# A change to a kernel

A Trainium2 kernel in raw Bass. Each change is traced through the code before it is run; then its result is given, and at the end why.

## The inputs

From the reference program:

~~~python
kernel_name = 'mk_macaron_d1_jaxref_r8_15e8fd'
_drawn_inputs = setup_inputs
def setup_inputs(seed: int=0):
    np.random.seed(seed)
    _w = jnp.asarray
    def _L0_attn_setup():
        import jax, jax.numpy as jnp
        import numpy as np
        D_MODEL = 128
        N_HEADS = 16
        WINDOW = 32
        SEQ = 512
        BATCH = 1
        NEG_INF = -1e+30
        key = jax.random.key(seed)
        ks = jax.random.split(key, 5)
        scale = 0.02
        inp = {'x': jax.random.normal(ks[0], (BATCH, SEQ, D_MODEL), jnp.float32)}
        for i, name in enumerate(['Wq', 'Wk', 'Wv', 'Wo']):
            inp[name] = jax.random.normal(ks[1 + i], (D_MODEL, D_MODEL), jnp.float32) * scale
        for name in ['bq', 'bk', 'bv', 'bo']:
            inp[name] = jnp.zeros((D_MODEL,), jnp.float32)
        return inp
    _L0_attn_in = _L0_attn_setup()
    def _L0_ffn_setup():
        import jax, jax.numpy as jnp
        import numpy as np
        D_MODEL = 128
        D_FF = 512
        NUM_EXPERTS = 8
        key = jax.random.key(seed)
        ks = jax.random.split(key, 8)
        scale_in = 1.0 / np.sqrt(D_MODEL)
        scale_ff = 1.0 / np.sqrt(D_FF)
        x = jax.random.normal(ks[0], (4, 256, D_MODEL), dtype=jnp.float32)
        gate_w = jax.random.uniform(ks[1], (NUM_EXPERTS, D_MODEL), jnp.float32, -scale_in, scale_in)
        gate_b = jax.random.uniform(ks[2], (NUM_EXPERTS,), jnp.float32, -scale_in, scale_in)
        expert_bias = jnp.zeros((NUM_EXPERTS,), dtype=jnp.float32)
        w1 = jax.random.uniform(ks[3], (NUM_EXPERTS, D_MODEL, D_FF), jnp.float32, -scale_in, scale_in)
        b1 = jax.random.uniform(ks[4], (NUM_EXPERTS, D_FF), jnp.float32, -scale_in, scale_in)
        w2 = jax.random.uniform(ks[5], (NUM_EXPERTS, D_FF, D_MODEL), jnp.float32, -scale_ff, scale_ff)
        b2 = jax.random.uniform(ks[6], (NUM_EXPERTS, D_MODEL), jnp.float32, -scale_ff, scale_ff)
        return {'x': x, 'gate_w': gate_w, 'gate_b': gate_b, 'expert_bias': expert_bias, 'w1': w1, 'b1': b1, 'w2': w2, 'b2': b2}
    _L0_ffn_in = _L0_ffn_setup()
    _d = {'L0_attn_x': _L0_attn_in['x'], 'L0_attn_Wq': _L0_attn_in['Wq'], 'L0_attn_bq': _L0_attn_in['bq'], 'L0_attn_Wk': _L0_attn_in['Wk'], 'L0_attn_bk': _L0_attn_in['bk'], 'L0_attn_Wv': _L0_attn_in['Wv'], 'L0_attn_bv': _L0_attn_in['bv'], 'L0_attn_Wo': _L0_attn_in['Wo'], 'L0_attn_bo': _L0_attn_in['bo'], 'L0_ffn_gate_w': _L0_ffn_in['gate_w'], 'L0_ffn_gate_b': _L0_ffn_in['gate_b'], 'L0_ffn_expert_bias': _L0_ffn_in['expert_bias'], 'L0_ffn_w1': _L0_ffn_in['w1'], 'L0_ffn_b1': _L0_ffn_in['b1'], 'L0_ffn_w2': _L0_ffn_in['w2'], 'L0_ffn_b2': _L0_ffn_in['b2']}
    _x0 = _d['L0_attn_x']
    _d['L0_attn_x'] = jax.random.normal(jax.random.fold_in(jax.random.key(seed), 1), (16, 256, 128), dtype=_x0.dtype)
    del _x0
    return _d
def setup_inputs(seed=0):
    import zlib
    import numpy as np
    out = dict(_drawn_inputs(seed))
    spreads = {'L0_attn_bq': (0.0, 0.8),
     'L0_attn_bk': (0.0, 0.8),
     'L0_attn_bv': (0.0, 0.301),
     'L0_attn_bo': (0.0, 0.1),
     'L0_ffn_expert_bias': (0.0, 0.1)}
    factors = {'L0_attn_Wq': 8.0, 'L0_attn_Wk': 8.0, 'L0_attn_Wv': 3.79}
    for name, (base, spread) in spreads.items():
        noise = np.random.default_rng([zlib.crc32(name.encode()), seed]).standard_normal(out[name].shape)
        drawn = base * np.exp(spread * noise) if base else spread * noise
        out[name] = jnp.asarray(drawn.astype(out[name].dtype))
    for name, factor in factors.items():
        out[name] = (out[name] * factor).astype(out[name].dtype)
    return out
~~~

## The kernel

This version passes the check below. Parts that the changes do not touch are left out, as marked.

~~~python
from contextlib import ExitStack
import numpy as np
import concourse.bass as bass
from concourse import mybir
F32 = mybir.dt.float32
BF16 = mybir.dt.bfloat16
I32 = mybir.dt.int32
ALU = mybir.AluOpType
ACT = mybir.ActivationFunctionType
AX = mybir.AxisListType
P = 128
BATCH, SEQ, D = 16, 256, 128
HEADS, HD, WINDOW = 16, 8, 32
EXPERTS, DFF = 8, 512
# ... lines 15 to 17 left out
TILES = TOKENS // P
HALF_TILES = TILES // 2
HALF_TOKENS = TOKENS // 2
GROUP = 4
GATES0 = TILES // GROUP
def gates(I):
    return (I + 1) * GATES0 // 2 if I < 2 else GATES0 + (I - 1) * BATCH // 2
FTILES = (HALF_TOKENS + EXPERTS * (P - 1)) // P
FLOOPS, FREST = divmod(FTILES, 4)
assert FREST == 3
EBITS = 3
EDIGITS = 24 // EBITS
EWORDS = -(-FTILES // EDIGITS)
FC = DFF // P
QB = 32
# ... lines 33 to 45 stand in the diff
def constants():
    c = np.zeros((P, N_CONSTS), np.float32)
    def put(name, a):
        at, n = CONSTS[name]
        c[:, at:at + n] = np.broadcast_to(a, (P, n))
    p = np.arange(P)
    q, k = (p % QB)[:, None], np.arange(2 * QB)[None, :]
    allowed = np.where(k < QB, k > q, k - QB <= q)
    block = np.where(allowed, 0.0, NEG)
    no_previous = np.where(allowed & (k >= QB), 0.0, NEG)
    put("ident", np.eye(P))
# ... lines 57 to 63 stand in the diff
    put("tile_steps", (P * np.arange(HALF_TILES))[None, :])
    put("earlier_expert", (e[None, :] < e[:, None]).reshape(1, -1))
    put("tile_number", np.arange(EWORDS * EDIGITS)[None, :])
    put("digit", (float(EXPERTS) ** np.arange(EDIGITS))[None, :])
# ... lines 68 to 72 left out
def wait(eng, sem, value):
    if isinstance(value, int) and value <= 0:
        return
    eng.wait_ge(sem, value)
# ... lines 77 to 90 left out
        top = self.words[1:]
# ... lines 92 to 105 left out
        self.eng, self.sem, self.base, self.k = eng, sem, 0, 0
    def then(self, ins):
        self.k += 1
        ins.then_inc(self.sem, 1)
        self.eng.wait_ge(self.sem, self.base + self.k)
# ... lines 111 to 115 left out
def macaron(nc, x, Wq, bq, Wk, bk, Wv, bv, Wo, bo, gate_w, gate_b, expert_bias, w1, b1, w2, b2, consts, ids, out):
    with ExitStack() as ctx:
        def sb(name, shape, dt=F32):
            return ctx.enter_context(nc.sbuf_tensor(name, shape, dt))
        def sem(name):
            return ctx.enter_context(nc.semaphore(name))
        X = sb("X", [P, TILES, D])
        XN = sb("XN", [P, TILES, D])
# ... lines 124 to 128 left out
        WQ, WK, WV, WO = (sb(n, [P, D]) for n in ("WQ", "WK", "WV", "WO"))
        BQKV = sb("BQKV", [P, 3])
# ... lines 131 to 133 left out
        C = sb("C", [P, N_CONSTS])
        def const(name):
# ... lines 136 to 144 stand in the diff
        GN = sb("GN", [P, 2, GROUP, D])
        GT = sb("GT", [P, 2, GROUP * D])
        L = sb("L", [P, TILES, EXPERTS])
        L0 = sb("L0", [P, GROUP, EXPERTS])
# ... lines 149 to 176 left out
        ys = sb("ys", [P, 4, D])
        IDS = sb("IDS", [P, (HALF_TILES + FTILES) * ID_RUN], I32)
        token_of = sb("token_of", [P, FTILES, ID_RUN], I32)
# ... lines 180 to 198 stand in the diff
        ids_d = nc.dram_tensor("sorted_ids", [FTILES * P, ID_RUN], I32, kind="Internal").ap()
        y_d = nc.dram_tensor("y_by_token", [HALF_TOKENS + FTILES * P, D], F32, kind="Internal").ap()
        x_loaded = [sem(f"x_loaded{g}") for g in range(4)]
        w_gate = sem("w_gate_loaded")
        w_attention = sem("w_attention_loaded")
# ... lines 204 to 208 left out
        const_ready = sem("const_ready")
        bufs_zeroed = sem("bufs_zeroed")
        dve_step = sem("dve_step")
        norm_waits = sem("norm_waits")
# ... lines 213 to 216 left out
        x_mid = sem("x_after_ffn")
# ... lines 218 to 220 left out
        gn_ready = sem("gn_ready")
        gx_full = sem("gx_full")
        gt_ready = sem("gt_ready")
        gl_full = sem("gl_full")
        gl_done = sem("gl_done")
# ... lines 226 to 248 left out
        an_ready = sem("an_ready")
        at_full = sem("at_full")
        at_ready = sem("at_ready")
        qk_full = sem("qk_full")
        qk_ready = sem("qk_ready")
# ... lines 254 to 263 stand in the diff
        o_read = sem("o_read")
        N_GATE, N_ATTENTION = 5, 7
# ... lines 266 to 273 left out
        def store_out(eng, q):
            eng.wait_ge(dve_phase, 5 + q)
            o_t = out.rearrange("b s d -> (b s) d").rearrange("(t p) d -> p t d", p=P)
            eng.dma_start(o_t[:, 4 * q:4 * q + 4, :], X[:, 4 * q:4 * q + 4, :]).then_inc(out_stored, 16)
        @block.sync
        def _(sp):
# ... lines 280 to 303 left out
            def store(I, j, s):
                if I == 3:
                    return
                sp.wait_ge(y_ready, done(I * FTILES + j))
                sp.dma_start(ys_d[I % 2][bass.ds(j * P, P), :], ys[:, s, :]).then_inc(y_stored[s], 16)
            def begin_ffn(I):
                if I == 2:
                    for q in range(4):
                        sp.wait_ge(gathered[0][q], 64)
                if I == 3:
                    for s in range(4):
                        sp.wait_ge(y_scattered[s], ID_SCATTERS)
                    sp.dma_start(token_of[:], ids_d.rearrange("(j p) w -> p j w", p=P)).then_inc(token_of_loaded, 16)
                sp.wait_ge(scattered[I], 16 * HALF_TILES)
# ... lines 318 to 323 stand in the diff
                    for s in range(4):
                        load(I, i * 4 + 4 + s, s)
                        store(I, i * 4 + s, s)
                for j in range(FTILES - FREST - 4, FTILES):
                    if j + 4 < FTILES:
                        load(I, j + 4, j % 4)
                    if j == FTILES - 2 and I in (0, 2):
# ... lines 331 to 336 stand in the diff
            for s in range(4):
                sp.wait_ge(y_scattered[s], ID_SCATTERS + transfers(1, s, 4, 0))
            for q in range(4):
                rows = slice(q * 4 * P, (q + 1) * 4 * P)
                sp.dma_start(YG[:, HALF_TILES + 4 * q:HALF_TILES + 4 * q + 4, :],
                             y_d[rows, :].rearrange("(t p) d -> p t d", p=P)).then_inc(y_back[q], 16)
            sp.wait_ge(out_stored, 16 * 8)
        @block.gpsimd
# ... lines 345 to 360 stand in the diff
                        out=xs_d[I % 2], out_offset=bass.IndirectOffsetOnAxis(ap=slot[I][:, t:t + 1], axis=0),
                        in_=XN[:, (I % 2) * HALF_TILES + t, :], in_offset=None).then_inc(scattered[I], 16)
# ... lines 363 to 370 left out
            def rsqrt(first, n, norm):
                tiles = slice(first, first + n)
                pool.wait_ge(mv_ready, norm + 1)
                chain.then(pool.tensor_tensor(var_eps[:, tiles], mv[:, tiles, 1], eps[:, tiles], ALU.add))
                return pool.tensor_tensor(rstd[:, tiles], var_eps[:, tiles], minus_half[:, tiles], ALU.pow)
            def normalised(dst, b, k):
                pool.sem_inc(pool_waits, 1)
                chain.then(pool.tensor_tensor(dst, x_of(b), mv[:, k:k + 2, 0:1].broadcast_to([P, 2, D]), ALU.subtract))
                return pool.tensor_tensor(dst, dst, rstd[:, k:k + 2].unsqueeze(2).broadcast_to([P, 2, D]), ALU.mult)
            def x_of(b):
# ... lines 381 to 400 stand in the diff
                                       ALU.add).then_inc(bo_added, 1)
            for h in range(2):
# ... lines 403 to 410 stand in the diff
                        for q in range(4):
                            pool.wait_ge(gathered[I][q], 64)
                if b == FIRST_STEP:
# ... lines 414 to 436 left out
        def _(act):
# ... lines 438 to 444 left out
            def gate_turned(G, s, tile, n, bank):
                act.wait_ge(gn_ready, G + 1)
                nc.scalar.copy(XN[:, bass.ds(tile, n), :], GN[:, s, 0:n, :])
                act.wait_ge(gx_full, G + 1)
                act.wait_ge(gl_full, AHEAD + G - 1)
                nc.scalar.copy(GT[:, s, 0:n * D], PS[:, bank, 0:n * D]).then_inc(gt_ready, 1)
            def ffn(I):
# ... lines 452 to 488 left out
                relu(j + 2, 0, e.next(2))
                act.sem_inc(act_phase, 1)
# ... lines 491 to 539 stand in the diff
                gate_turned(G, G % 2, G * GROUP, GROUP, GATE_X_B[G % 2])
            act.wait_ge(w_ffn, 64)
            nc.scalar.mul(B2[:], B2[:], 0.5).then_inc(b2_halved, 1)
            act.sem_inc(act_phase, 1)
# ... lines 544 to 549 stand in the diff
            ffn(3)
# ... lines 551 to 553 left out
        def _(dve):
            chain = Chain(dve, dve_step)
            e = Experts(dve, "dve")
            for c in (w1_ready, hb_ready, y_ready, gl_done):
                dve.sem_inc(c, AHEAD)
            for s in range(4):
                dve.sem_inc(y_stored[s], 16)
            def prepare_constants():
                def repeated(name, n):
                    return const(name).unsqueeze(1).broadcast_to([P, n, 2 * QB])
# ... lines 564 to 574 stand in the diff
                dve.sem_inc(norm_waits, 1)
                for t in range(k, k + n):
                    last = nc.vector.bn_aggr(mv[:, t, :], stats[:, t, :])
                return last
            def tile_statistics(tile, k):
                return nc.vector.bn_stats(stats[:, k, :], X[:, bass.ds(tile, 1), :].rearrange("p o d -> p (o d)"))
            def half_statistics(h):
                for t in range(HALF_TILES):
                    tile = h * HALF_TILES + t
                    if tile % (TILES // 4) == 0:
                        dve.wait_ge(x_loaded[tile // (TILES // 4)], 16)
                        dve.sem_inc(norm_waits, 1)
                    last = nc.vector.bn_stats(stats[:, tile, :], X[:, tile, :])
                chain.then(last)
                statistics(h * HALF_TILES, HALF_TILES).then_inc(mv_ready, 1)
            def gate_norm(G):
                dve.wait_ge(gt_ready, AHEAD + G - 1)
                for t in range(GROUP):
                    tile = G * GROUP + t
# ... lines 594 to 603 stand in the diff
                                        ALU.add).then_inc(gl_done, 1)
            def route(I, meanwhile=lambda: None):
                shape = [P, HALF_TILES, EXPERTS]
                logits = L[:, (I % 2) * HALF_TILES:(I % 2 + 1) * HALF_TILES, :]
                dve.wait_ge(gl_done, AHEAD + gates(I))
# ... lines 609 to 635 left out
                    r_ge[:], const("tile_number").unsqueeze(2).broadcast_to([P, EWORDS * EDIGITS, EXPERTS]),
# ... lines 637 to 688 left out
                add_b2(j + 2, 2, FLOOPS, e.next(2))
# ... lines 690 to 753 stand in the diff
            def ffn_ahead(I):
                def ahead():
                    dve.sem_inc(dve_phase, 1)
                    begin_ffn(I)
                return ahead
            for h in range(2):
                dve.wait_ge(rstd_ready, h + 1)
                first, end = h * GATES0 // 2, (h + 1) * GATES0 // 2
                gate_norm(first)
                gate_norm(first + 1)
                for G in range(first, end):
                    if G + 2 < end:
                        gate_norm(G + 2)
                    dve.wait_ge(gl_done, AHEAD + G)
# ... lines 768 to 786 left out
            def first_half():
                for q in range(4):
                    dve.wait_ge(gathered[2][q], 64)
                    add_ffn(4 * q, 4).then_inc(dve_phase, 1)
            ffn(3, first_half)
            for q in range(4):
                dve.wait_ge(y_back[q], 16)
                add_ffn(HALF_TILES + 4 * q, 4).then_inc(dve_phase, 1)
        @block.tensor
        def _(pe):
            for c in (xt_full, ha_full, hb_full, y_full, gl_full):
# ... lines 798 to 812 stand in the diff
                pe.wait_ge(oh_ready, I + 1)
                pe.wait_ge(gl_done, AHEAD + gates(I))
# ... lines 815 to 818 left out
                for k in range(HALF_TILES):
                    last = mm(PS[:, BANK_DVE, P:P + EXPERTS], ones_b[:], oh[:, k * EXPERTS:(k + 1) * EXPERTS],
                              start=False, stop=(k == HALF_TILES - 1))
                last.then_inc(rank_full, 1)
            def ffn(I):
# ... lines 824 to 836 left out
                def down(j, s):
# ... lines 838 to 841 left out
                    for c in range(FC):
                        last = mm(PS[:, Y_B[s], 0:D], hT[:, s, c, :], w2s[:, s, c, :],
# ... lines 844 to 860 left out
                down(j + 2, 0)
# ... lines 862 to 952 stand in the diff
                first, end = h * GATES0 // 2, (h + 1) * GATES0 // 2
                for G in range(first, end + 1):
                    if G < end:
                        pe.wait_ge(gt_ready, AHEAD + G - 1)
                        gate_turn(G, G % 2, GROUP, GATE_X_B[G % 2])
                    if G > first:
                        pe.wait_ge(gl_done, AHEAD + G - 2)
# ... lines 960 to 969 left out
            def after_loop():
# ... lines 971 to 976 stand in the diff
            pe.wait_ge(act_phase, 4)
# ... lines 978 to 985 stand in the diff
def attention_schedule(eng, step, chain=None, steps=0, before=lambda b: None, after_loop=lambda: None,
                       after=lambda b: None, first=FIRST_STEP):
# ... lines 988 to 995 left out
    with eng.Fori(0, count) as i:
        if chain:
            chain.enter(i, 2 * steps)
        for s in range(2):
            step(i * 2 + (LOOP[0] + s), s, lambda k: True)
        if chain:
            chain.leave(count)
# ... lines 1003 to 1009 stand in the diff
        "L0_ffn_b1", "L0_ffn_w2", "L0_ffn_b2"]
# ... lines 1011 to 1028 left out
~~~

## The check

Each version is built for the chip and then run in the instruction-level simulator with its race detector on. The run must end, and the outputs must be finite and agree with the reference within bounds. A version can fail by a data race, a semaphore race, a deadlock, NaN or inf, wrong values, a read of memory that it has not written, or a refusal by the build. The simulator fills memory that was never written with NaN and refuses most reads of bytes that still belong to an earlier tile.

## Change 1, to the kernel above

~~~diff
--- before.py
+++ after.py
@@ -33,13 +33,15 @@
 NQB = SEQ // QB
 G4 = HEADS // 4
 KPAD = QB + SEQ
+VW = QB + 4
 SCALE = float(HD) ** -0.5
 AHEAD = 4
 CONSTS = {}
 _at = 0
-for _name, _n in (("ident", P), ("mask", 2 * QB), ("mask_first", 2 * QB), ("head_col", 4), ("head_row_bd", P),
+for _name, _n in (("ident", P), ("mask", 2 * QB), ("mask_first", 2 * QB), ("head_col", 4),
                   ("before", P), ("rank_down", EXPERTS), ("tile_steps", HALF_TILES),
-                  ("earlier_expert", EXPERTS * EXPERTS), ("tile_number", EWORDS * EDIGITS), ("digit", EDIGITS)):
+                  ("earlier_expert", EXPERTS * EXPERTS), ("tile_number", EWORDS * EDIGITS), ("digit", EDIGITS),
+                  ("repeated", P), ("previous", QB), ("quarter_col", 4)):
     CONSTS[_name] = (_at, _n)
     _at += _n
 N_CONSTS = _at
@@ -57,7 +59,9 @@
     put("mask", block)
     put("mask_first", no_previous)
     put("head_col", (p[:, None] // HD) % 4 == np.arange(4)[None, :])
-    put("head_row_bd", (p[None, :] // HD) % 4 == p[:, None] // QB)
+    put("repeated", p[None, :] % QB == (p % QB)[:, None])
+    put("previous", (p % QB)[:, None] > np.arange(QB)[None, :])
+    put("quarter_col", (p // QB)[:, None] == np.arange(4)[None, :])
     put("before", p[:, None] < p[None, :])
     e = np.arange(EXPERTS)
     put("rank_down", (EXPERTS - e)[None, :])
@@ -136,9 +140,8 @@
             at, n = CONSTS[name]
             return C[:, at:at + n]
         ident = const("ident")
-        ident_b = sb("ident_b", [P, P], BF16)
-        mask_b = sb("mask_b", [P, 512], BF16)
-        mask_first_b = sb("mask_first_b", [P, 512], BF16)
+        repeated_b = sb("repeated_b", [P, P], BF16)
+        mask_b = sb("mask_b", [P, NQB * 2 * QB], BF16)
         before_b = sb("before_b", [P, P], BF16)
         ones_b = sb("ones_b", [P, P], BF16)
         BQM = sb("BQM", [P, 4])
@@ -180,19 +183,22 @@
         zeros = sb("zeros", [P, D])
         AN = sb("AN", [P, 2, 2, D])
         AT = sb("AT", [P, 2, SEQ])
-        QH = sb("QH", [P, 2, 4, SEQ])
-        KG = sb("KG", [P, 2, G4, KPAD])
-        VB = sb("VB", [P, 2, NQB, P])
-        top = sb("top", [P, 2, 16])
-        E = sb("E", [P, 2, 16 * 2 * QB])
-        PT = sb("PT", [P, 2, (NQB + 1) * 256])
-        rden = sb("rden", [P, SEQ])
-        ON = sb("ON", [P, SEQ])
+        QH = sb("QH", [P, 2, NQB, 4 * QB])
+        KS = sb("KS", [P, 2, KPAD])
+        WVX = sb("WVX", [P, 4, 3, QB])
+        VB = sb("VB", [P, 2, NQB * 2 * G4, VW])
+        top = sb("top", [P, G4 * NQB])
+        E = sb("E", [P, 2, G4 * NQB, QB])
+        PT = sb("PT", [P, 2, G4 * NQB, QB])
+        PU = sb("PU", [P, 2, G4 * NQB, QB])
+        rden = sb("rden", [P, 2 * G4, 4])
+        ON = sb("ON", [P, 2, D])
         OT = sb("OT", [P, SEQ])
         PS = ctx.enter_context(nc.psum_tensor("PS", [P, 8, 512], F32))
         BANK_ACT, BANK_DVE = 6, 7
         GATE_X_B, GATE_L_B = (BANK_ACT, 0), (BANK_DVE, 1)
-        ND = (4, 5)
+        TURN_B, QK_B, V_B, O_B = 4, 5, 6, 7
+        LOGITS_AT = 2 * G4 * VW
         XT_B, HA_B, HB_B, Y_B = (0, 1), (2, 3), (4, 5), (6, 7)
         xs_d = [nc.dram_tensor(f"sorted_x{h}", [FTILES * P, D], F32, kind="Internal").ap() for h in range(2)]
         ys_d = [nc.dram_tensor(f"sorted_y{h}", [FTILES * P, D], F32, kind="Internal").ap() for h in range(2)]
@@ -254,10 +260,16 @@
         v_full = sem("v_full")
         v_ready = sem("v_ready")
         s_full = sem("scores_full")
+        s_half = sem("scores_of_previous_copied")
+        s_read = sem("scores_packed")
         s_ready = sem("scores_ready")
         e_ready = sem("exp_ready")
         pt_ready = sem("probs_turned")
+        pu_ready = sem("probs_of_previous")
         pv_full = sem("pv_full")
+        ot_full = sem("ot_full")
+        xn_copied = sem("xn_copied")
+        weights_turned = sem("value_weights_ready")
         on_ready = sem("normalised_ready")
         ot_ready = sem("ot_ready")
         o_full = sem("o_full")
@@ -318,6 +330,11 @@
                 sp.wait_ge(xt_full, done(I * FTILES - 1))
                 for s in range(4):
                     load(I, s, s)
+            def keep_normed():
+                with sp.Fori(0, BATCH // 2) as i:
+                    for s in range(2):
+                        sp.wait_ge(gn_ready, i * 2 + (GATES0 + s + 1))
+                        sp.dma_start(XN[:, bass.ds(i * 4 + 2 * s, 2), :], GN[:, s, 0:2]).then_inc(xn_copied, 16)
             begin_ffn(0)
             for I in range(4):
                 with sp.Fori(0, FLOOPS - 1) as i:
@@ -331,6 +348,7 @@
                         begin_ffn(I + 1)
                     store(I, j, j % 4)
                 if I == 1:
+                    keep_normed()
                     begin_ffn(2)
             for q in range(4):
                 store_out(sp, q)
@@ -345,16 +363,20 @@
         def _(pool):
             pool.memset(zeros[:], 0.0).then_inc(zeros_ready, 1)
             chain = Chain(pool, pool_step)
+            pool.sem_inc(xn_copied, 16 * AHEAD)
             pool.memset(ones_b[:], 1.0)
             pool.memset(eps[:], EPS)
             chain.then(pool.memset(minus_half[:], -0.5))
             pool.memset(VB[:], 0.0)
-            pool.memset(KG[:], 0.0).then_inc(bufs_zeroed, 1)
+            pool.memset(KS[:], 0.0).then_inc(bufs_zeroed, 1)
             def spread(k, n):
                 return range(HALF_TILES * k // n, HALF_TILES * (k + 1) // n)
             def scatter(I, tiles):
                 pool.wait_ge(slots_ready, I + 1)
-                pool.wait_ge(gt_ready, AHEAD + gates(I))
+                if I < 2:
+                    pool.wait_ge(gt_ready, AHEAD + gates(I))
+                else:
+                    pool.wait_ge(xn_copied, 16 * (AHEAD + gates(I) - GATES0))
                 pool.wait_ge(pads_zeroed[I % 2], 16)
                 for t in tiles:
                     pool.indirect_dma_start(
@@ -381,20 +403,27 @@
                 return X[:, bass.ds(b * 2, 2), :]
             def add_ffn(b):
                 pool.tensor_tensor(x_of(b), x_of(b), YG[:, bass.ds(b * 2, 2), :], ALU.add).then_inc(x_mid, 1)
+            def mask_previous(b, s):
+                pool.wait_ge(pt_ready, b + 1)
+                wait(pool, pv_full, b - 1)
+                pool.tensor_tensor(PU[:, s], PT[:, s], const("previous").unsqueeze(1).broadcast_to([P, G4 * NQB, QB]),
+                                   ALU.mult).then_inc(pu_ready, 1)
             def step(b, s, have):
-                if have(3) and not (isinstance(b, int) and b < 0):
-                    add_ffn(b + 3)
-                if not have(3) and not have(-1):
+                if have(-1):
+                    mask_previous(b - 1, 1 - s)
+                if have(4) and not (isinstance(b, int) and b < 0):
+                    add_ffn(b + 4)
+                if not have(3) and not have(-3):
                     return
-                chain.then(rsqrt(4 * s, 4, b + (2 - FIRST_STEP)))
-                if have(-1):
-                    pool.wait_ge(gt_ready, AHEAD + GATES0 + b - 2)
+                o = 1 - s
+                chain.then(rsqrt(4 * o, 4, b + (1 - FIRST_STEP)))
+                if have(-3):
+                    wait(pool, gx_full, GATES0 + b - 4 if have(-5) else 0)
+                    wait(pool, xn_copied, b * 16 if have(-5) else 0)
+                    normalised(GN[:, o, 0:2], b - 3, 4 * o + 2).then_inc(gn_ready, 1)
                 if have(3):
                     wait(pool, at_full, b + 2)
-                if have(-1):
-                    normalised(GN[:, 1 - s, 0:2], b - 1, 4 * s + 2).then_inc(gn_ready, 1)
-                if have(3):
-                    normalised(AN[:, 1 - s], b + 3, 4 * s).then_inc(an_ready, 1)
+                    normalised(AN[:, o], b + 3, 4 * o).then_inc(an_ready, 1)
                     pool.wait_ge(an_ready, b + 4)
                     pool.sem_inc(pool_waits, 1)
                     pool.tensor_tensor(x_of(b + 3), x_of(b + 3), BO[:].unsqueeze(1).broadcast_to([P, 2, D]),
@@ -403,8 +432,16 @@
                 rsqrt(h * HALF_TILES, HALF_TILES, h).then_inc(rstd_ready, 1)
             for I in range(2):
                 scatter(I, range(HALF_TILES))
+            pool.wait_ge(w_attention, 16 * N_ATTENTION)
+            pool.wait_ge(const_ready, 1)
+            wv = WV[:].rearrange("p (g r j) -> p r g j", r=4, j=HD)
+            for t, sign in enumerate((-1.0, 1.0, 1.0)):
+                for r in range(4):
+                    pool.tensor_scalar(WVX[:, r, t, :].rearrange("p (g j) -> p g j", j=HD), wv[:, r], sign, None, ALU.mult)
+            chain.then(pool.tensor_copy(VB[:, :, :, QB:VW].rearrange("p s m h -> p (s m) h"),
+                                        const("quarter_col").unsqueeze(1).broadcast_to([P, 2 * NQB * 2 * G4, 4])))
+            pool.sem_inc(weights_turned, 1)
             gather(0, range(HALF_TILES))
-            pool.wait_ge(w_attention, 16 * N_ATTENTION)
             def before(b):
                 for first, I in ((FIRST_STEP, 0), (LOOP[0], 1)):
                     if b == first:
@@ -491,49 +528,58 @@
             def at_copy(b, s):
                 act.wait_ge(at_full, b + 1)
                 wait(act, v_full, b - 1)
-                nc.scalar.copy(AT[:, s, :], PS[:, BANK_ACT, 0:SEQ]).then_inc(at_ready, 1)
+                nc.scalar.copy(AT[:, s, :], PS[:, TURN_B, 0:SEQ]).then_inc(at_ready, 1)
             def qk_copy(b, s):
                 act.wait_ge(qk_full, b + 1)
-                wait(act, s_full, 2 * b - 2)
+                wait(act, s_full, b - 1)
                 for h in range(4):
-                    nc.scalar.activation(QH[:, s, h, :], PS[:, BANK_ACT, 0:SEQ], ACT.Identity,
+                    nc.scalar.activation(QH[:, s, :, h * QB:(h + 1) * QB],
+                                         PS[:, QK_B, 0:SEQ].rearrange("p (k q) -> p k q", q=QB), ACT.Identity,
                                          bias=BQM[:, h:h + 1], scale=const("head_col")[:, h:h + 1])
-                for g in range(G4):
-                    r = slice(32 * g, 32 * g + 32)
-                    last = nc.scalar.activation(KG[r, s, g, QB:KPAD], PS[r, BANK_ACT, SEQ:2 * SEQ], ACT.Identity,
-                                                bias=BQKV[r, 1:2])
-                last.then_inc(qk_ready, 1)
-            def exp(b, u):
-                act.wait_ge(s_ready, 2 * b + u + 1)
-                nc.scalar.activation(E[:, u, :], E[:, u, :], ACT.Exp, scale=SCALE).then_inc(e_ready, 1)
+                nc.scalar.activation(KS[:, s, QB:KPAD], PS[:, QK_B, SEQ:2 * SEQ], ACT.Identity,
+                                     bias=BQKV[:, 1:2]).then_inc(qk_ready, 1)
+            def copy_previous(b, s):
+                act.wait_ge(s_full, b + 1)
+                wait(act, pt_ready, b - 1)
+                nc.scalar.copy(E[:, s], PS[:, 0:G4, :].rearrange("p g (m w k) -> p (g m) w k", w=2, k=QB)[:, :, 0, :]
+                               ).then_inc(s_half, 1)
+            def exp(b, s):
+                act.wait_ge(s_ready, b + 1)
+                e2 = E[:, s].rearrange("p m k -> p (m k)")
+                nc.scalar.activation(e2, e2, ACT.Exp, scale=SCALE).then_inc(e_ready, 1)
+            def gate_copy(b, s, beside):
+                act.wait_ge(gx_full, GATES0 + b + 1)
+                if beside:
+                    act.wait_ge(ot_full, b + 3)
+                act.wait_ge(gl_full, AHEAD + GATES0 + b - 1)
+                nc.scalar.copy(GT[:, s, 0:2 * D], PS[:, TURN_B, SEQ:2 * SEQ]).then_inc(gt_ready, 1)
             def ot_bias(b):
-                act.wait_ge(on_ready, b + 1)
+                act.wait_ge(ot_full, b + 1)
                 wait(act, o_full, b)
-                nc.scalar.activation(OT[:], ON[:], ACT.Identity, bias=BQKV[:, 2:3]).then_inc(ot_ready, 1)
+                nc.scalar.activation(OT[:], PS[:, TURN_B, 0:SEQ], ACT.Identity, bias=BQKV[:, 2:3]).then_inc(ot_ready, 1)
             def values(b, s):
                 act.wait_ge(v_full, b + 1)
                 wait(act, pv_full, b - 1)
                 for r in range(4):
                     rows = slice(32 * r, 32 * r + 32)
-                    last = nc.scalar.copy(
-                        VB[rows, s].rearrange("p k (g r j) -> p (k g) r j", r=4, j=HD)[:, :, r, :],
-                        PS[rows, BANK_ACT, 2 * D:].rearrange("p (m j) -> p m j", j=HD))
+                    last = nc.scalar.copy(VB[rows, s, :, r * HD:(r + 1) * HD],
+                                          PS[rows, V_B, :].rearrange("p (m j) -> p m j", j=HD))
                 last.then_inc(v_ready, 1)
             def step(b, s, have):
                 if have(0):
-                    exp(b, 0)
-                if have(-2):
-                    gate_turned(GATES0 + b - 2, s, (b - 2) * 2, 2, BANK_ACT)
-                if have(1):
-                    values(b + 1, 1 - s)
-                if have(0):
-                    exp(b, 1)
+                    values(b, s)
                 if have(2):
                     at_copy(b + 2, s)
+                if have(1):
+                    copy_previous(b + 1, 1 - s)
+                if have(0):
+                    exp(b, s)
+                if have(2):
+                    qk_copy(b + 2, s)
+                if have(-3):
+                    gate_copy(b - 3, 1 - s, have(-1))
                 if have(-1):
                     ot_bias(b - 1)
-                if have(2):
-                    qk_copy(b + 2, s)
             act.wait_ge(const_ready, 1)
             act.wait_ge(bufs_zeroed, 1)
             for G in range(GATES0):
@@ -544,6 +590,7 @@
             ffn(0)
             ffn(1)
             act.wait_ge(w_attention, 16 * N_ATTENTION)
+            act.wait_ge(weights_turned, 1)
             attention_schedule(act, step)
             act.sem_inc(act_phase, 1)
             ffn(2)
@@ -564,11 +611,10 @@
                 def blocks(mask, at, n):
                     return mask[:, at * 2 * QB:(at + n) * 2 * QB].rearrange("p (m k) -> p m k", k=2 * QB)
                 dve.wait_ge(w_gate, 16 * N_GATE)
-                nc.vector.tensor_copy(ident_b[:], ident)
+                nc.vector.tensor_copy(repeated_b[:], const("repeated"))
                 nc.vector.tensor_copy(before_b[:], const("before"))
-                nc.vector.tensor_copy(blocks(mask_b, 0, 8), repeated("mask", 8))
-                nc.vector.tensor_copy(blocks(mask_first_b, 0, 4), repeated("mask_first", 4))
-                nc.vector.tensor_copy(blocks(mask_first_b, 4, 4), repeated("mask", 4))
+                nc.vector.tensor_copy(blocks(mask_b, 0, 1), repeated("mask_first", 1))
+                nc.vector.tensor_copy(blocks(mask_b, 1, NQB - 1), repeated("mask", NQB - 1))
                 nc.vector.tensor_scalar(BQM[:], const("head_col"), BQKV[:, 0:1], None,
                                         ALU.mult).then_inc(const_ready, 1)
             def statistics(k, n):
@@ -594,10 +640,10 @@
                     last = nc.vector.tensor_scalar(GN[:, G % 2, t, :], X[:, tile, :], mv[:, tile, 0:1],
                                                    rstd[:, tile:tile + 1], ALU.subtract, ALU.mult)
                 last.then_inc(gn_ready, 1)
-            def gate_logits(G, tile, n, bank):
+            def gate_logits(G, tile, n, bank, at=2 * D):
                 dve.wait_ge(gl_full, AHEAD + G + 1)
                 chain.then(nc.vector.tensor_tensor(
-                    L0[:, 0:n], PS[:, bank, 2 * D:2 * D + n * EXPERTS].rearrange("p (t e) -> p t e", t=n),
+                    L0[:, 0:n], PS[:, bank, at:at + n * EXPERTS].rearrange("p (t e) -> p t e", t=n),
                     GB[:, 0, :].unsqueeze(1).broadcast_to([P, n, EXPERTS]), ALU.add))
                 nc.vector.tensor_tensor(L[:, bass.ds(tile, n), :], L0[:, 0:n],
                                         GB[:, 1, :].unsqueeze(1).broadcast_to([P, n, EXPERTS]),
@@ -690,64 +736,67 @@
             def add_ffn(tile, n):
                 xt = X[:, tile:tile + n, :]
                 return nc.vector.tensor_tensor(xt, xt, YG[:, tile:tile + n, :], ALU.add)
-            def softmax(b, u):
-                sc = PS[:, 2 * u:2 * u + 2, :].rearrange("p k (m n) -> p (k m) n", n=2 * QB)
-                dve.wait_ge(s_full, 2 * b + u + 1)
-                chain.then(nc.vector.tensor_reduce(top[:, u, :], sc, AX.X, ALU.max))
-                nc.vector.tensor_tensor(E[:, u, :].rearrange("p (m n) -> p m n", n=2 * QB), sc,
-                                        top[:, u, :].unsqueeze(2).broadcast_to([P, 16, 2 * QB]),
+            def pack(b, s):
+                sc = PS[:, 0:G4, :].rearrange("p g (m w k) -> p (g m) w k", w=2, k=QB)
+                dve.wait_ge(s_half, b + 1)
+                nc.vector.tensor_tensor(E[:, s], E[:, s], sc[:, :, 1, :], ALU.max).then_inc(s_read, 1)
+            def subtract_max(b, s):
+                dve.wait_ge(s_read, b + 1)
+                dve.sem_inc(norm_waits, 1)
+                chain.then(nc.vector.tensor_reduce(top[:], E[:, s], AX.X, ALU.max))
+                nc.vector.tensor_tensor(E[:, s], E[:, s], top[:].unsqueeze(2).broadcast_to([P, G4 * NQB, QB]),
                                         ALU.subtract).then_inc(s_ready, 1)
-            def turn(b, s, u):
-                dve.wait_ge(e_ready, 2 * b + u + 1)
+            def turn(b, s):
+                dve.wait_ge(e_ready, b + 1)
                 wait(dve, pv_full, b - 1)
-                at = 4 * u * 256 + QB
-                dst = PT[:, s, :]
-                dst = bass.AP(dst.tensor, dst.offset + at, [dst.ap[0], [2 * QB, 16], [256 - QB, 2], [1, QB]])
-                nc.vector.transpose(dst, E[:, u, :].rearrange("p (m k n) -> p m k n", k=2, n=QB)).then_inc(pt_ready, 1)
-            def normalise(b, s):
+                nc.vector.transpose(PT[:, s], E[:, s]).then_inc(pt_ready, 1)
+            def normalise(b):
+                sums = PS[:, O_B, 0:2 * G4 * VW].rearrange("p (m w) -> p m w", w=VW)
                 dve.wait_ge(pv_full, b + 1)
-                chain.then(nc.vector.reciprocal(rden[:], PS[:, ND[s], SEQ:2 * SEQ]))
-                wait(dve, ot_ready, b)
-                nc.vector.tensor_tensor(ON[:], PS[:, ND[s], 0:SEQ], rden[:], ALU.mult).then_inc(on_ready, 1)
+                chain.then(nc.vector.reciprocal(rden[:], sums[:, :, QB:VW]))
+                wait(dve, ot_full, b)
+                nc.vector.tensor_tensor(ON[:].rearrange("p u (g h j) -> p (u g) h j", g=G4, j=HD),
+                                        sums[:, :, 0:QB].rearrange("p m (h j) -> p m h j", j=HD),
+                                        rden[:].unsqueeze(3).broadcast_to([P, 2 * G4, 4, HD]),
+                                        ALU.mult).then_inc(on_ready, 1)
             def residual(b):
                 dve.wait_ge(o_full, b + 1)
                 dve.wait_ge(bo_added, b + 1)
                 xt = X[:, bass.ds(b * 2, 2), :]
-                nc.vector.tensor_tensor(xt, xt, PS[:, BANK_DVE, 0:2 * D].rearrange("p (t n) -> p t n", t=2),
+                nc.vector.tensor_tensor(xt, xt, PS[:, O_B, 0:2 * D].rearrange("p (t n) -> p t n", t=2),
                                         ALU.add).then_inc(o_read, 1)
             def step(b, s, have):
                 if have(0):
-                    softmax(b, 0)
-                    softmax(b, 1)
-                if have(-1):
-                    normalise(b - 1, 1 - s)
+                    pack(b, s)
+                if have(-4):
+                    dve.wait_ge(gl_full, AHEAD + GATES0 + b - 3)
+                if have(-2):
+                    residual(b - 2)
+                if have(-4):
+                    gate_logits(GATES0 + b - 4, (b - 4) * 2, 2, O_B, LOGITS_AT)
                 if have(0):
-                    turn(b, s, 0)
-                if have(3):
-                    dve.wait_ge(x_mid, b + 4)
+                    subtract_max(b, s)
+                if have(4):
+                    dve.wait_ge(x_mid, b + 5)
                     dve.sem_inc(norm_waits, 1)
                     for t in range(2):
-                        last = tile_statistics((b + 3) * 2 + t, 4 * s + t)
-                if have(0):
-                    turn(b, s, 1)
+                        last = tile_statistics((b + 4) * 2 + t, 4 * s + t)
                 if have(-2):
-                    dve.wait_ge(gl_full, AHEAD + GATES0 + b - 1)
-                if have(-1):
-                    residual(b - 1)
-                if have(-2):
-                    gate_logits(GATES0 + b - 2, (b - 2) * 2, 2, BANK_DVE)
-                if have(-1):
-                    dve.wait_ge(o_read, b)
+                    dve.wait_ge(o_read, b - 1)
                     dve.sem_inc(norm_waits, 1)
                     for t in range(2):
-                        last = tile_statistics((b - 1) * 2 + t, 4 * s + 2 + t)
-                if have(3) or have(-1):
+                        last = tile_statistics((b - 2) * 2 + t, 4 * s + 2 + t)
+                if have(4) or have(-2):
                     chain.then(last)
-                    wait(dve, an_ready, min(b + 2, BATCH) if isinstance(b, int) else b + 2)
-                    if have(-3):
-                        dve.wait_ge(gn_ready, GATES0 + b - 2)
-                    first, end = 0 if have(3) else 2, 4 if have(-1) else 2
+                    wait(dve, an_ready, min(b + 3, BATCH) if isinstance(b, int) else b + 3)
+                    if have(-4):
+                        dve.wait_ge(gn_ready, GATES0 + b - 3)
+                    first, end = 0 if have(4) else 2, 4 if have(-2) else 2
                     statistics(4 * s + first, end - first).then_inc(mv_ready, 1)
+                if have(-1):
+                    normalise(b - 1)
+                if have(0):
+                    turn(b, s)
             half_statistics(0)
             half_statistics(1)
             prepare_constants()
@@ -798,15 +847,15 @@
                 pe.sem_inc(c, AHEAD)
             def mm(*a, **k):
                 return nc.tensor.matmul(*a, skip_group_check=True, **k)
-            def gate_turn(G, s, n, bank):
+            def gate_turn(G, s, n, bank, at=0):
                 pe.wait_ge(gn_ready, G + 1)
                 for t in range(n):
-                    last = nc.tensor.transpose(PS[:, bank, t * P:(t + 1) * P], GN[:, s, t, :], ident)
+                    last = nc.tensor.transpose(PS[:, bank, at + t * P:at + (t + 1) * P], GN[:, s, t, :], ident)
                 last.then_inc(gx_full, 1)
-            def gate_mm(G, s, n, bank):
+            def gate_mm(G, s, n, bank, at=2 * D):
                 pe.wait_ge(gt_ready, AHEAD + G + 1)
                 for t in range(n):
-                    last = mm(PS[:, bank, 2 * D + t * EXPERTS:2 * D + (t + 1) * EXPERTS], GT[:, s, t * P:(t + 1) * P],
+                    last = mm(PS[:, bank, at + t * EXPERTS:at + (t + 1) * EXPERTS], GT[:, s, t * P:(t + 1) * P],
                               GW[:], start=True, stop=True)
                 last.then_inc(gl_full, 1)
             def route(I):
@@ -862,91 +911,103 @@
             def turn_a(b, s):
                 pe.wait_ge(an_ready, b + 1)
                 for t in range(2):
-                    last = nc.tensor.transpose(PS[:, BANK_ACT, t * P:(t + 1) * P], AN[:, s, t, :], ident)
+                    last = nc.tensor.transpose(PS[:, TURN_B, t * P:(t + 1) * P], AN[:, s, t, :], ident)
                 last.then_inc(at_full, 1)
             def project_qk(b, s):
                 pe.wait_ge(at_ready, b + 1)
-                mm(PS[:, BANK_ACT, 0:SEQ], WQ[:], AT[:, s, :], start=True, stop=True)
-                mm(PS[:, BANK_ACT, SEQ:2 * SEQ], WK[:], AT[:, s, :], start=True, stop=True).then_inc(qk_full, 1)
+                mm(PS[:, QK_B, 0:SEQ], WQ[:], AT[:, s, :], start=True, stop=True)
+                mm(PS[:, QK_B, SEQ:2 * SEQ], WK[:], AT[:, s, :], start=True, stop=True).then_inc(qk_full, 1)
             def project_v(b, s):
-                pe.wait_ge(at_ready, b + 1)
                 for k in range(NQB):
+                    n = 3 if k + 1 < NQB else 2
                     for r in range(4):
-                        last = mm(PS[32 * r:32 * r + 32, BANK_ACT, 2 * D + k * 32:2 * D + (k + 1) * 32],
-                                  AT[:, s, k * QB:(k + 1) * QB],
-                                  WV[:].rearrange("p (g r j) -> p g r j", r=4, j=HD)[:, :, r, :],
-                                  start=True, stop=True)
+                        last = mm(PS[32 * r:32 * r + 32, V_B, 2 * k * QB:(2 * k + n) * QB],
+                                  AT[:, s, k * QB:(k + 1) * QB], WVX[:, r, 0:n, :].rearrange("p t c -> p (t c)"),
+                                  start=(k == 0), stop=True)
                 last.then_inc(v_full, 1)
-            def scores(b, s, u):
+            def scores(b, s):
                 pe.wait_ge(qk_ready, b + 1)
-                wait(pe, s_ready, 2 * b + u - 1)
-                for k in range(2):
-                    mask = mask_first_b if u == 0 and k == 0 else mask_b
-                    mm(PS[:, 2 * u + k, :], ident_b[:], mask[:], start=True, stop=False)
-                    for c in range(2):
-                        q = QB * (4 * u + 2 * k + c)
-                        for h in range(4):
-                            last = mm(PS[32 * h:32 * h + 32, 2 * u + k, 256 * c:256 * c + 256],
-                                      QH[:, s, h, q:q + QB], KG[:, s, :, q:q + 2 * QB], start=False, stop=True)
+                wait(pe, s_read, b)
+                for g in range(G4):
+                    r = slice(32 * g, 32 * g + 32)
+                    mm(PS[:, g, :], repeated_b[r, :], mask_b[r, :], start=True, stop=False)
+                for k in range(NQB):
+                    for g in range(G4):
+                        r = slice(32 * g, 32 * g + 32)
+                        last = mm(PS[:, g, 2 * k * QB:2 * (k + 1) * QB], QH[r, s, k, :],
+                                  KS[r, s, k * QB:(k + 2) * QB], start=False, stop=True)
                 last.then_inc(s_full, 1)
-            def weigh(b, s, u):
-                pe.wait_ge(pt_ready, 2 * b + u + 1)
+            def weigh(b, s):
+                pe.wait_ge(pt_ready, b + 1)
+                pe.wait_ge(pu_ready, b + 1)
                 pe.wait_ge(v_ready, b + 1)
-                if u == 0:
-                    wait(pe, on_ready, b - 1)
-                for kb in (range(3) if u == 0 else range(3, NQB)):
-                    n = min(2 * QB, SEQ - kb * QB)
+                for u in range(2):
                     for g in range(G4):
-                        rhs = PT[:, s, (kb + 1) * 256 + g * 64:(kb + 1) * 256 + g * 64 + n]
-                        r = slice(32 * g, 32 * g + 32)
-                        mm(PS[r, ND[s], kb * QB:kb * QB + n], VB[:, s, kb, r], rhs, start=(kb == 0), stop=False)
-                        last = mm(PS[r, ND[s], SEQ + kb * QB:SEQ + kb * QB + n], bd_ones(g), rhs, start=False,
-                                  stop=True)
-                if u == 1:
-                    last.then_inc(pv_full, 1)
-            def bd_ones(g):
-                return const("head_row_bd")[:, 32 * g:32 * g + 32]
+                        at = (u * G4 + g) * VW
+                        for c in range(4):
+                            k = 4 * u + c
+                            last = mm(PS[32 * c:32 * c + 32, O_B, at:at + VW], PT[:, s, g * NQB + k, :],
+                                      VB[:, s, (2 * k + 1) * G4 + g, :], start=True, stop=(k == 0))
+                        for c in range(4):
+                            k = 4 * u + c
+                            if k:
+                                last = mm(PS[32 * c:32 * c + 32, O_B, at:at + QB], PU[:, s, g * NQB + k, :],
+                                          VB[:, s, 2 * k * G4 + g, 0:QB], start=False, stop=True)
+                last.then_inc(pv_full, 1)
+            def turn_o(b):
+                pe.wait_ge(on_ready, b + 1)
+                for t in range(2):
+                    last = nc.tensor.transpose(PS[:, TURN_B, t * P:(t + 1) * P], ON[:, t, :], ident)
+                last.then_inc(ot_full, 1)
             def project_o(b):
                 pe.wait_ge(ot_ready, b + 1)
                 for t in range(2):
-                    last = mm(PS[:, BANK_DVE, t * D:(t + 1) * D], OT[:, t * P:(t + 1) * P], WO[:],
+                    last = mm(PS[:, O_B, t * D:(t + 1) * D], OT[:, t * P:(t + 1) * P], WO[:],
                               start=True, stop=True)
                 last.then_inc(o_full, 1)
             def step(b, s, have):
-                if have(-1):
-                    weigh(b - 1, 1 - s, 1)
-                if have(1) or have(-2):
-                    wait(pe, qk_ready, b + 2 if have(1) else BATCH)
-                first = isinstance(b, int) and b < 0
-                if first and have(1):
-                    scores(b + 1, 1 - s, 0)
-                if have(1):
-                    project_v(b + 1, 1 - s)
+                if have(-3) and (have(-2) or have(-4)):
+                    pe.wait_ge(o_read, b - 2)
+                if have(-5) and (have(-2) or have(-4)):
+                    pe.wait_ge(gl_done, AHEAD + GATES0 + b - 4)
                 if have(-2):
-                    wait(pe, gt_ready, AHEAD + GATES0 + b - 2)
-                    gate_turn(GATES0 + b - 2, s, 2, BANK_ACT)
-                if have(1) and not first:
-                    scores(b + 1, 1 - s, 0)
+                    pe.wait_ge(on_ready, b - 1)
+                    project_o(b - 2)
+                if have(-4):
+                    gate_mm(GATES0 + b - 4, s, 2, O_B, LOGITS_AT)
                 if have(2):
-                    if have(-2):
-                        pe.wait_ge(gt_ready, AHEAD + GATES0 + b - 1)
-                    if have(1):
-                        pe.wait_ge(v_ready, b + 2)
+                    wait(pe, ot_ready, b - 1 if have(-2) else 0)
                     turn_a(b + 2, s)
                 if have(1):
-                    scores(b + 1, 1 - s, 1)
+                    scores(b + 1, 1 - s)
+                if have(2):
+                    wait(pe, qk_ready, b + 2 if have(1) else 0)
+                    project_qk(b + 2, s)
                 if have(-1):
-                    wait(pe, o_read, b - 1)
-                    wait(pe, gl_done, AHEAD + GATES0 + b - 2)
-                    project_o(b - 1)
-                if have(-2):
-                    if not have(-1):
-                        pe.wait_ge(gl_done, AHEAD + GATES0 + b - 2)
-                    gate_mm(GATES0 + b - 2, s, 2, BANK_DVE)
-                if have(2):
-                    project_qk(b + 2, s)
-                if have(0):
-                    weigh(b, s, 0)
+                    if have(-2):
+                        pe.wait_ge(o_read, b - 1)
+                    if have(-4):
+                        pe.wait_ge(gl_done, AHEAD + GATES0 + b - 3)
+                    wait(pe, on_ready, b - 1 if have(-2) else 0)
+                    weigh(b - 1, 1 - s)
+                if have(1):
+                    pe.wait_ge(at_ready, b + 2)
+                    wait(pe, v_ready, b + 1 if have(0) else 0)
+                    project_v(b + 1, 1 - s)
+                if have(-3):
+                    if have(2):
+                        pe.wait_ge(at_ready, b + 3)
+                    elif have(-2):
+                        pe.wait_ge(ot_ready, b - 1)
+                    else:
+                        pe.wait_ge(gt_ready, AHEAD + GATES0 + b - 3)
+                    gate_turn(GATES0 + b - 3, 1 - s, 2, TURN_B, SEQ)
+                if have(-1):
+                    if have(2):
+                        pe.wait_ge(at_ready, b + 3)
+                    elif have(-2):
+                        pe.wait_ge(ot_ready, b - 1)
+                    turn_o(b - 1)
             pe.wait_ge(w_gate, 16 * N_GATE)
             pe.wait_ge(const_ready, 1)
             for h in range(2):
@@ -971,6 +1032,7 @@
                 route(2)
                 pe.wait_ge(dve_phase, 3)
             pe.wait_ge(w_attention, 16 * N_ATTENTION)
+            pe.wait_ge(weights_turned, 1)
             attention_schedule(pe, step, after_loop=after_loop)
             pe.wait_ge(gl_done, AHEAD + GATES0 + BATCH)
             route(3)
@@ -978,8 +1040,8 @@
             pe.wait_ge(dve_phase, 4)
             ffn(2)
             ffn(3)
-FIRST_STEP, LAST_STEP = -3, BATCH + 2
-LOOP = (2, BATCH - 4)
+FIRST_STEP, LAST_STEP = -4, BATCH + 4
+LOOP = (4, BATCH - 4)
 FFN_STEPS = -1
 def straight_step(step, b):
     step(b, b % 2, lambda k: 0 <= b + k < BATCH)
@@ -1003,7 +1065,7 @@
     after_loop()
     for b in range(LOOP[1], LAST_STEP):
         straight(b)
-STEPS_OF_DVE = 5
+STEPS_OF_DVE = 4
 STEPS_OF_POOL = 4
 _INS = ["L0_attn_x", "L0_attn_Wq", "L0_attn_bq", "L0_attn_Wk", "L0_attn_bk", "L0_attn_Wv", "L0_attn_bv",
         "L0_attn_Wo", "L0_attn_bo", "L0_ffn_gate_w", "L0_ffn_gate_b", "L0_ffn_expert_bias", "L0_ffn_w1",
~~~

### Trace

1. Hunks in order.
- Constants: `VW = QB + 4` (36). `head_row_bd` leaves; `repeated`, `previous` and `quarter_col` arrive.
- SBUF: `QH`, `KS`, `WVX`, `VB`, `top`, `E`, `PT`, `PU`, `rden` and `ON` are new or reshaped. PSUM: scores take banks 0 to 3, `TURN_B` 4, `QK_B` 5, `V_B` 6, `O_B` 7.
- Semaphores: `s_half`, `s_read`, `pu_ready`, `ot_full`, `xn_copied`, `weights_turned`.
- Sync: `keep_normed` copies GN to XN. Pool: `mask_previous`, WVX and VB constants, new GN waits, scatter wait.
- ACT, DVE and PE: the attention steps are rewritten. Schedule: steps -4 to 19, loop 4 to 11, `STEPS_OF_DVE = 4`.

2. Does the packed softmax compute the same attention? For query q, `mask` allows previous keys j > q and current keys j <= q, so each j has one allowed source. `copy_previous` followed by `ALU.max` selects it. In block 0 a position j > q holds two masked values, and its exponential vanishes after the row maximum is subtracted. `previous` is `p % QB > q`, the turned orientation, so PU keeps exactly the previous-key weights. The output is PT·V_k + PU·(V_{k-1} − V_k), the required sum.

3. Does `project_v` form that difference? Signs (-1, 1, 1) put -V_k in slot 2k, V_k in 2k+1 and V_k in 2k+2. Block k+1 then adds -V_{k+1} to slot 2k+2. At k=0 `start=(k == 0)` clears each quadrant's bank bits and columns 0:96 are written. At k=1, columns 64:96 accumulate and 96:160 overwrite. At k=7, n=2 and the range is 448:512, inside the bank. The Trainium skill's PSUM page gives this bank × quadrant rule. `values` maps column m = slot·4+g to `VB[rows, s, m, r*HD:...]`, as `weigh` reads it.

4. Are the other accumulation groups sound? In `scores`, each mask product writes a whole bank from rows 32g, then the QH products add from the same row tile. No bank receives two row tiles. In `weigh`, each quadrant c starts at `at`, and its PU product follows before the next g starts. Eight groups of 36 end at column 288 = `LOGITS_AT`; two tiles of logits end at 304.

5. Do the new buffers have writers? Pool fills WVX and VB columns 32:36 before `pool.sem_inc(weights_turned, 1)`, after a chained last copy. ACT and PE both wait for it. The KS padding comes from `pool.memset(KS[:], 0.0)`, behind `bufs_zeroed`. Initialization closes. Rough growth: VB +10 KiB, PU +8 KiB and WVX +1.5 KiB against KG −7 KiB and PT −10 KiB; ON and the mask buffers move little. No space concern arises.

6. Can PE and ACT meet in bank 4? At b=5, `turn_a(7)` waits `ot_ready` 4, which is `ot_bias(3)`; ACT's `gate_copy(1)` precedes that in its queue. `gate_turn` and `turn_o(4)` wait `at_ready` 8, so `at_copy(7)` has finished. `gate_copy(2)` waits `ot_full` 5, so both turns are complete. At b=18, `gate_turn` for block 15 waits `gt_ready` AHEAD+23, the copy of block 14. Bank 4 closes.

7. Can PE and DVE meet in bank 7? At b=5, `project_o(3)` waits `on_ready` 4, so `normalise(3)` is done. `residual(3)` waits first for the gate product's `gl_full` AHEAD+10, then `o_full`. `weigh(4)` waits `o_read` 4 and `gl_done` AHEAD+10. Closed. Banks 0 to 3 pass from PE through `s_full` to ACT, through `s_half` to DVE, and return by `s_read`. Bank 6 returns by `v_ready`; bank 5 by `qk_ready`.

8. Do slots and statistics hold? DVE step b leaves `mv_ready` at b+7. Pool step b asks for b+6, the preceding DVE step, whose blocks are b+3 and b-3 at offset 4(1-s); these match. DVE's next overwrite waits `an_ready` b+3 and `gn_ready` GATES0+b-3. PT's next write waits `pv_full`, which also follows PU. E waits `pt_ready`; QH waits `s_full`; OT waits `o_full`. DVE has four chained operations: maximum, statistics, reciprocal and logits. Pool also has four.

9. Is there a cycle? In step b, PE scores(b+1) needs pack(b); ACT then copies and runs exp(b). DVE's normalise needs weigh(b-1), whose turned probabilities come from DVE step b-1. Pool's statistics likewise come from step b-1. The chain always reaches earlier work, so no deadlock appears. At loop entry b=4, `have(-5)` is True although no block exists: it waits `gx_full` 8 and `xn_copied` 64, both already available.

10. Who protects GN from the new DMA read? Sync runs:
`sp.wait_ge(gn_ready, i * 2 + (GATES0 + s + 1))`
`sp.dma_start(XN[...], GN[:, s, 0:2]).then_inc(xn_copied, 16)`.
It never waits for its preceding copy. Pool waits `xn_copied, b * 16` before rewriting `GN[:, o, 0:2]`. The initial value is 64.

11. Run by hand. At b=3 Pool writes block 0 in slot 0, and Sync may issue copy 0. At b=4 Pool writes block 1 in slot 1 after the vacuous wait for 64, and Sync may issue copy 1. At b=5 Pool wants to write block 2 in slot 0 and waits for 80. Copies 0 and 1 can both be in flight, both incrementing `xn_copied`. Fifteen increments from copy 0 plus one from copy 1 also make 80. Does another wait imply copy 0's completion? `gx_full` 9 only covers the PE's read. `at_full` stands for the PE as well. Neither passes through Sync's DMA.

12. Does one queue repair this? The Trainium skill's DMA page says that completion is not FIFO per issuing engine, and that two in-flight DMAs sharing a semaphore can satisfy a wait before the earlier one lands; it calls for one semaphore per in-flight slot. At b=6 the wait for 96 has the same problem with copies 1 and 2. It persists through the loop.

13. The scatter repeats it. For I=2, `gates(2) - GATES0` is 8 and the wait is 192. Copy 8 may already be in flight, so its increments can stand in for missing ones of copy 7. For I=3 the value is 320, the total of all copies, so this final wait is unambiguous. The underlying unsafe outcome is also a GN or XN data race, but the ambiguous wait on the semaphore is met first.

14. The arithmetic, PSUM handoffs and schedule closed. The remaining fault is the shared `xn_copied` across overlapping copies, first at Pool step 5. A semaphore race is forecast. The uncertainty is whether the detector orders equal increments from the same DMA queue more strongly than the chip does.

Verdict before the run: it fails with a semaphore race (chance of passing: 27 in 100).

### Result

The version failed with a semaphore race.

~~~text
SemaphoreRace: Pool (I-1065) waits for semaphore $198 xn_copied >= 80, which can be met by SP (I-336) (incremented it to 80) and also by SP (I-348) (incremented it to 96): on hardware the wait may pass after either.
~~~

## Trying a fix

Steps 10 to 13 found this fault. Pool's wait for `xn_copied` >= 80 wants copy 0 (SP I-336), while copy 1 (SP I-348, to 96) may be in flight. Making each Sync copy wait for its predecessor covers GN and both scatter waits with one line.

~~~diff
--- before.py
+++ after.py
@@ -335,4 +335,5 @@
                     for s in range(2):
                         sp.wait_ge(gn_ready, i * 2 + (GATES0 + s + 1))
+                        sp.wait_ge(xn_copied, i * 32 + 16 * (AHEAD + s))
                         sp.dma_start(XN[:, bass.ds(i * 4 + 2 * s, 2), :], GN[:, s, 0:2]).then_inc(xn_copied, 16)
             begin_ffn(0)
~~~

Copy 2i+s now issues only after `xn_copied` holds the initial 64 plus 16 for every earlier copy. Increments that a Pool wait does not count are therefore ordered after those it does count. No cycle arises: the previous copy is already issued and needs nothing further, and the 64 comes early from Pool. The counts end at 320, as before. The main risk is a second fault in the rewritten attention that stopping at this race hid. Chance of passing: 80 in 100.

The patched version passed the check.

The run confirms that the printed race is gone and that no second fault showed; the patched version was not run on a chip. The patch cures the fault but adds more order than two slots need: it gives up the overlap of copy c with copy c+1, which one semaphore per slot would keep.

## Why change 1 failed

The Trainium skill's DMA page decides the case: a DMA's engines finish independently, so two DMAs in flight on one semaphore can fill each other's count. A chip could pass Pool's wait early and overwrite `GN[:, o, 0:2]` while copy 0 still reads it, spoiling XN (not run).

Before the change, ACT wrote XN in `gate_turned` with `nc.scalar.copy`, and its later copy in the same queue raised `gt_ready`. Pool's GN rewrite and `scatter` waited on that count, which no DMA raised.

The trace in hindsight. The forecast of a semaphore race was right. Steps 10 to 12 decided it. Step 13's claim that copy 8 may be in flight at the I=2 scatter rests on left-out lines that place that scatter, and the message does not name that wait; in the patched version copy 8 is issued only after copy 7 has landed, wherever the scatter stands. The closing doubt is settled: the detector does not take the queue alone as ordering the increments of two DMAs. It accepts them once Sync waits for the earlier copy. The patched version's pass supports steps 2 to 9 in the simulator.

To carry over. When a change adds alternating-slot DMA copies counted on one semaphore, check whether the next slot's copy can be issued before the earlier one's full increment is awaited; if so, an intermediate threshold identifies neither copy, even on one queue.
